# A change to a kernel

A Trainium2 kernel in raw Bass. Each change is traced through the code before it is run; then its result is given, and at the end why.

## The inputs

The reference program's inputs, by name, type and shape:

~~~text
x: float32 [8, 512, 512]
condB_theta: float32 [8]
condB_phi: float32 [8]
itok_B_34_63: int32 [8]
fside_Bx16xSxS_0: float32 [8, 16, 512, 512]
itok_B_0_15: int32 [8]
condB_dt: float32 [8]
mask_Bx1xSxS_bk0: bool [8, 1, 512, 512]
L1_cond_W_ada: float32 [512, 1024]
L1_cond_b_ada: float32 [1024]
L1_cond_Wq: float32 [512, 512]
L1_cond_bq: float32 [512]
L1_cond_Wk: float32 [512, 512]
L1_cond_bk: float32 [512]
L1_cond_Wv: float32 [512, 512]
L1_cond_bv: float32 [512]
L1_cond_Wo: float32 [512, 512]
L1_cond_bo: float32 [512]
L1_cond_W1: float32 [512, 2048]
L1_cond_b1: float32 [2048]
L1_cond_W2: float32 [2048, 512]
L1_cond_b2: float32 [512]
L1_cond_g2: float32 [512]
L1_cond_beta2: float32 [512]
L2_cond_down_W: float32 [128, 512]
L2_cond_down_b: float32 [128]
L2_cond_up_W: float32 [512, 128]
L2_cond_up_b: float32 [512]
L2_cond_expert_W: float32 [16, 128, 128]
L2_cond_expert_b: float32 [16, 128]
L2_cond_domain_emb: float32 [16, 128]
L2_cond_ln_gamma: float32 [512]
L2_cond_ln_beta: float32 [512]
L3_cond_A_grid: float32 [2, 512, 512]
L3_cond_B_grid: float32 [3, 512, 512]
~~~

## The kernel

This version passes the check below. Parts that the changes do not touch are left out, as marked.

~~~python
import math
from contextlib import ExitStack
import concourse.bass as bass
import concourse.mybir as mybir
from concourse.alu_op_type import AluOpType as ALU
ACT = mybir.ActivationFunctionType
F32 = mybir.dt.float32
F32R = mybir.dt.float32r
BF16 = mybir.dt.bfloat16
I32 = mybir.dt.int32
U8 = mybir.dt.uint8
P = 128
S = 512
D = 512
T = S // P
DT = D // P
HEADS = 16
DH = D // HEADS
# ... lines 19 to 23 left out
FT = FF // P
ADP = 128
EXPERTS = 16
# ... lines 27 to 36 left out
def apart(engine, passed):
    engine.sem_inc(passed, 1)
def identity(nc, pool, ident, zeroed):
    nc.gpsimd.memset(ident[:, :], 0.0).then_inc(zeroed, 1)
    pool.wait_ge(zeroed, 1)
    return nc.gpsimd.affine_select(out=ident[:, :], in_=ident[:, :], compare_op=ALU.not_equal, fill=1.0,
                                   base=0, pattern=[[-1, P]], channel_multiplier=1)
def setup(nc, a, cond_dram, bias_dram, w1_dram):
    B = a["x"].shape[0]
    with ExitStack() as ctx:
        def sb(name, shape, dt=F32):
            return ctx.enter_context(nc.sbuf_tensor("su_" + name, shape, dt))
        def sem(name):
            return ctx.enter_context(nc.semaphore("su_" + name))
        ident = sb("ident", [P, P])
# ... lines 52 to 66 left out
        ps_t = ctx.enter_context(nc.psum_tensor("su_ps_t", [P, 512], F32))
        ps_c = ctx.enter_context(nc.psum_tensor("su_ps_c", [P, 2, 512], F32))
        ps_b = ctx.enter_context(nc.psum_tensor("su_ps_b", [P, 512], F32))
# ... lines 70 to 78 left out
        rows_done, stored = sem("rows_done"), sem("stored")
        SMALL = 7
        with nc.Block() as block:
            @block.sync
            def _(sp):
# ... lines 84 to 96 left out
                for i in range(PARTS):
                    sp.wait_ge(w1_rest, i + 1)
                    sp.dma_start(w1_dram[i * TILES:(i + 1) * TILES].rearrange("f p n -> p f n"),
                                 w1_split[i][:, :, :, :, :].rearrange("p f k t n -> p f (k t n)").bitcast(F32)).then_inc(stored, 16)
                sp.wait_ge(rows_done, 2)
                sp.dma_start(cond_dram, cond[:, :]).then_inc(stored, 16)
                sp.dma_start(bias_dram, bias[:, :]).then_inc(stored, 16)
                sp.wait_ge(stored, 32 + 16 * PARTS)
# ... lines 105 to 107 left out
            def _(pool):
                identity(nc, pool, ident, zeroed).then_inc(ident_made, 1)
# ... lines 110 to 158 left out
            def _(pe):
                pe.wait_ge(ident_made, 1)
                pe.wait_ge(waved, 2)
                for t in range(DT):
                    last = nc.tensor.transpose(ps_t[:, t * B:(t + 1) * B], silu[:, t * P:(t + 1) * P], ident[0:B, 0:B])
                last.then_inc(turned, 1)
                pe.wait_ge(turned_out, 1)
                pe.wait_ge(wada_in, 16)
                for c in range(2):
                    for t in range(DT):
                        last = nc.tensor.matmul(ps_c[0:B, c, :], silu_t[:, t, :], w_ada[:, t, c * D:(c + 1) * D],
                                                start=(t == 0), stop=(t == DT - 1))
                last.then_inc(cond_mm, 1)
                pe.wait_ge(wo_in, 48)
                for t in range(DT):
                    last = nc.tensor.matmul(ps_b[:, :], bv[:, t:t + 1].to_broadcast([P, P]), wo[:, t, :],
                                            start=(t == 0), stop=(t == DT - 1))
                last.then_inc(bias_mm, 1)
def attention(nc, a, cond_dram, bias_dram, x1_dram):
    B = a["x"].shape[0]
    with ExitStack() as ctx:
        def sb(name, shape, dt=F32):
            return ctx.enter_context(nc.sbuf_tensor("at_" + name, shape, dt))
        def sem(name):
            return ctx.enter_context(nc.semaphore("at_" + name))
        def bank(name):
            return ctx.enter_context(nc.psum_tensor("at_" + name, [P, 512], F32))
        ident = sb("ident", [P, P])
# ... lines 187 to 203 left out
        xt = [sb(f"xt_{part}", [P, DT, S], F32R) for part in ("hi", "lo")]
        v_sb = sb("v_sb", [P, T, D])
        q_parts = [sb(f"q_{part}", [P, S], F32R) for part in ("hi", "lo")]
        k_parts = [sb(f"k_{part}", [P, S], F32R) for part in ("hi", "lo")]
        KR = 3 * DH
        q_stack = [sb(f"q_stack{i}", [KR, GH, S], F32R) for i in range(2)]
        k_stack = [sb(f"k_stack{i}", [KR, GH, S], F32R) for i in range(2)]
        SLOTS = 4
        RING = SLOTS * GH
        passed = ctx.enter_context(nc.semaphore("at_passed"))
        probs = sb("probs", [P, RING, S])
        probs_t = [sb(f"probs_t{i}", [P, GH, T, P]) for i in range(2)]
        neg_max = [sb(f"neg_max{i}", [P, GH]) for i in range(2)]
        sums = [sb(f"sums{i}", [P, GH]) for i in range(2)]
        spoilt = [sb(f"spoilt{i}", [P, GH]) for i in range(2)]
        recip = [sb(f"recip{i}", [P, GH]) for i in range(2)]
        recip_b = [sb(f"recip_b{i}", [P, P]) for i in range(2)]
        ctx_t = sb("ctx_t", [P, GROUPS, S])
        ps_s = [bank(f"ps_s{i}") for i in range(2)]
        ps_p = [bank(f"ps_p{i}") for i in range(2)]
        ps_x = [bank(f"ps_x{i}") for i in range(2)]
        ps_m = [bank(f"ps_m{i}") for i in range(2)]
        weights_in, zeroed, ident_made, consts = sem("weights_in"), sem("zeroed"), sem("ident_made"), sem("consts")
        raw_in = [sem(f"raw_in{i}") for i in range(3)]
        x_landed, cond_landed, mask_landed = sem("x_landed"), sem("cond_landed"), sem("mask_landed")
        bias_landed = [sem(f"bias_landed{i}") for i in range(SLOTS)]
        mask_made, bias_masked = sem("mask_made"), sem("bias_masked")
        norm_chain, rstd_made, xn_ready, residual_made = sem("norm_chain"), sem("rstd_made"), sem("xn_ready"), sem("residual_made")
        mod_chain = sem("mod_chain")
        rounded, weights_rounded, weights_split = sem("rounded"), sem("weights_rounded"), sem("weights_split")
        stacked = [sem(f"stacked{i}") for i in range(2)]
        job_filled = [sem(f"job_filled{i}") for i in range(2)]
        job_taken = [sem(f"job_taken{i}") for i in range(2)]
        scores_ready, scores_biased, probs_ready = sem("scores_ready"), sem("scores_biased"), sem("probs_ready")
# ... lines 238 to 245 stand in the diff
        JOBS = T + 2 * GROUPS + DT + T
        NJ = JOBS // 2
        BEFORE = JOB_X // 2
        BEHIND = (3, 1)
        PARTS = DT + 2 * GROUPS
        PART_X, PART_Q0 = 2 * (GROUPS - 1), 2 * (GROUPS - 1) + DT
        TURN, TAKE, CONTEXT, SPREAD = 2, 3, 8, 11
        STACKS = 16 * 3 * GH
        MOD = 2 * T
        NORM = 8 * T + 3 * T
        bias_dram_tiles = a["fside_Bx16xSxS_0"].rearrange("b h (p t) k -> b h t p k", t=T)
        def job_q(g):
            return T + 2 * (g - 1)
        def filled(b, n):
            return NJ * (b + 1) + n // 2 + 1
        def slot_q(g):
            return max((g - 1) * T * GH - 2, 0)
        def slot_o(j):
            return (STEPS - T + j) * GH + SPREAD + 3
        ON_POOL = [u for g in range(1, GROUPS) for u in range(slot_q(g), slot_q(g) + 8)]
        STACK_AT = {3: [(0, 0), (0, 1)], 4: [(1, 0)], 5: [(1, 1)], 6: [(2, 0)], 7: [(2, 1)], 10: [(3, 0)], 11: [(3, 1)]}
        SLOT_X = slot_o(0) - 6
        SLOT_Q0, SLOT_K0 = slot_o(0) + 0, slot_o(1) + 1
        with nc.Block() as block:
            @block.sync
            def _(sp):
                for counted in job_taken:
                    sp.sem_inc(counted, BEFORE)
                for counted in [*job_taken, *turned_taken, *stacked, x1_stored, mod_chain, norm_chain]:
                    sp.sem_inc(counted, START)
                def next_inputs(n):
                    sp.dma_start(x_in[:, :, :], a["x"][n].rearrange("(p t) d -> p t d", t=T)).then_inc(x_landed, 16)
                    sp.dma_start(cond[:, :], cond_dram[n].partition_broadcast(P)).then_inc(cond_landed, 16)
                    sp.dma_start(mask_in[:, :, :], a["mask_Bx1xSxS_bk0"][n, 0].rearrange("(p t) k -> p t k", t=T)).then_inc(mask_landed, 16)
# ... lines 280 to 289 left out
                for w, n, landed in ((residual, "Wq", raw_in[0]), (ctx_t, "Wk", raw_in[1]), (v_sb, "Wv", raw_in[2]),
                                     (wo, "Wo", weights_in)):
                    sp.dma_start(w[:, :, :], a["L1_cond_" + n].rearrange("(t p) n -> p t n", p=P)).then_inc(landed, 16)
                sp.dma_start(bq_raw[:, :], a["L1_cond_bq"].rearrange("(t p) -> p t", p=P), allow_slow_non_contiguous=True).then_inc(weights_in, 16)
                sp.dma_start(bk[:, :], a["L1_cond_bk"].rearrange("(t p) -> p t", p=P), allow_slow_non_contiguous=True).then_inc(weights_in, 16)
                sp.dma_start(bo[:, :], bias_dram).then_inc(weights_in, 16)
# ... lines 296 to 311 left out
                sp.wait_ge(x1_stored, START + 16 * B)
            @block.gpsimd
            def _(pool):
                g_ = nc.gpsimd
                identity(nc, pool, ident, zeroed).then_inc(ident_made, 1)
                g_.memset(power[:, :], -0.5).then_inc(ident_made, 1)
                g_.memset(eps[:, :], EPS).then_inc(ident_made, 1)
                def inverse_deviation(n):
                    pool.wait_ge(norm_chain, START + NORM * n + NORM - T)
# ... lines 321 to 323 left out
                    g_.tensor_tensor(rstd[:, :], rstd[:, :], power[:, :], ALU.pow).then_inc(rstd_made, 1)
                def modulate(n, t):
                    if t == 0:
                        pool.wait_ge(norm_chain, START + NORM * n + NORM)
                        pool.wait_ge(rstd_made, n + 1)
# ... lines 329 to 332 left out
                def residual_of(b, t):
                    if t == 0:
                        pool.wait_ge(x1_stored, START + 16 * b)
# ... lines 336 to 358 left out
            def norm_steps(dve, v, n):
                k = [0]
                def link(ins):
                    ins.then_inc(norm_chain, 1)
                    k[0] += 1
                def ready():
                    dve.wait_ge(norm_chain, START + NORM * n + k[0])
# ... lines 366 to 391 left out
                dve.wait_ge(rstd_made, n + 1)
# ... lines 393 to 398 left out
            def _(dve):
                v = nc.vector
                dve.sem_inc(ctx_taken, 2)
# ... lines 402 to 406 left out
                dve.wait_ge(weights_in, 16 * 4)
                v.tensor_scalar(bq[:, :], bq_raw[:, :], DH ** -0.5, None, ALU.mult).then_inc(consts, 1)
                dve.wait_ge(ident_made, 3)
                v.tensor_copy(ident_bf[:, :], ident[:, :]).then_inc(consts, 1)
                dve.wait_ge(norm_chain, START + NORM)
# ... lines 412 to 454 left out
                def take_turned(b, u):
                    s, h = u // GH, u % GH
                    dve.wait_ge(probs_turned, UNITS * b + u + 1 + RING)
                    if h == 1:
                        dve.wait_ge(ctx_ready, STEPS * b + s + 1)
# ... lines 460 to 472 left out
                def take_ctx(b, s):
                    g, t = s // T, s % T
                    dve.wait_ge(recip_copied, STEPS * b + s + 1)
                    v.tensor_tensor(ctx_t[:, g, t * P:(t + 1) * P], ps_x[s % 2][:, 0:P], recip_b[s % 2][:, :],
                                    ALU.mult).then_inc(ctx_taken, 1)
# ... lines 478 to 485 left out
                for i in range(2):
                    dve.wait_ge(job_taken[i], START + NJ - BEHIND[i])
                    dve.sem_inc(job_taken[i], BEHIND[i])
# ... lines 489 to 524 left out
            def _(act):
# ... lines 526 to 554 left out
                def take_turned(b, u):
                    s, h = u // GH, u % GH
                    act.wait_ge(probs_turned, UNITS * b + u + 1 + RING)
                    if h == 0:
                        act.wait_ge(ctx_ready, STEPS * b + s + 1)
                    nc.scalar.copy(probs_t[s % 2][:, h, :, :].rearrange("p t k -> p (t k)"),
                                   ps_p[u % 2][:, :]).then_inc(turned_taken[u % 2], 1)
                def copy_recip(b, s):
                    act.wait_ge(recip_spread, STEPS * b + s + 1)
                    act.wait_ge(ctx_taken, STEPS * b + s + 1)
# ... lines 565 to 572 left out
                with act.Fori(0, B) as b:
# ... lines 574 to 592 left out
                    act.dma_start(x1_dram[b].rearrange("(p t) d -> p t d", t=T), residual[:, :, :]).then_inc(x1_stored, 16)
            @block.tensor
            def _(pe):
                def job(b, n, products, quarters=range(4)):
# ... lines 597 to 600 left out
                    for k in range(share * quarters[0], share * (quarters[-1] + 1)):
                        lhs, rhs = products[k]
                        last = nc.tensor.matmul(ps_m[i][:, :], lhs, rhs, start=(k == 0), stop=(k == len(products) - 1))
                    if quarters[-1] == 3:
                        last.then_inc(job_filled[i], 1)
# ... lines 606 to 629 left out
                def turn(b, u):
# ... lines 631 to 633 left out
                    for t in range(T):
                        last = nc.tensor.transpose(ps_p[u % 2][:, t * P:(t + 1) * P],
                                                   probs[:, u % RING, t:S:T], ident[:, :])
                    last.then_inc(probs_turned, 1)
                def context(b, s, t):
                    g = s // T
                    if t == 0:
                        for i in range(2):
                            pe.wait_ge(turned_taken[i], START + (UNITS // 2) * b + 2 * s + 2)
                        pe.wait_ge(ctx_taken, STEPS * b + s + 1)
                    for h in range(GH):
                        col = g * P + h * DH
                        last = nc.tensor.matmul(ps_x[s % 2][h * DH:(h + 1) * DH, 0:P], v_sb[:, t, col:col + DH],
# ... lines 647 to 649 left out
                    last.then_inc(ctx_ready, 1)
                    pe.wait_ge(recip_ready, STEPS * b + s + 1)
                    for h in range(GH):
                        last = nc.tensor.matmul(ps_x[s % 2][h * DH:(h + 1) * DH, P:2 * P],
                                                recip[s % 2][:, h:h + 1].to_broadcast([P, DH]), ident[:, :],
                                                start=True, stop=True)
                    last.then_inc(recip_spread, 1)
                def turn_x(b, t):
# ... lines 658 to 661 left out
                    for j in range(T):
                        last = nc.tensor.transpose(ps_m[i][:, j * P:(j + 1) * P], xn[:, j, t * P:(t + 1) * P], ident[:, :])
                    last.then_inc(job_filled[i], 1)
# ... lines 665 to 669 left out
                pe.wait_ge(weights_in, 16 * 4)
# ... lines 671 to 673 left out
                pe.sem_inc(probs_turned, RING)
                pe.sem_inc(ctx_ready, 2)
                for i in range(2):
                    pe.sem_inc(job_filled[i], BEFORE)
# ... lines 678 to 681 left out
                for i in range(2):
                    pe.wait_ge(job_filled[i], NJ - BEHIND[i])
                    pe.sem_inc(job_filled[i], BEHIND[i])
                with pe.Fori(0, B) as b:
# ... lines 686 to 689 left out
                    for t in range(slot_o(T - 1) + 1):
# ... lines 691 to 708 left out
                        for j in range(T):
                            if t == slot_o(j):
                                pe.wait_ge(ctx_taken, STEPS * b + STEPS - T + j + 1 + 2)
                                job(b, JOB_O[j], [(ctx_t[:, g, j * P:(j + 1) * P], wo[:, g, :]) for g in range(GROUPS)])
def feed_forward(nc, a, x1_dram, w1_dram, edge_dram, ghost_dram, out_dram):
    B = a["x"].shape[0]
    with ExitStack() as ctx:
        def sb(name, shape, dt=F32):
            return ctx.enter_context(nc.sbuf_tensor("ff_" + name, shape, dt))
        def sem(name):
            return ctx.enter_context(nc.semaphore("ff_" + name))
        def bank(name):
            return ctx.enter_context(nc.psum_tensor("ff_" + name, [P, 512], F32))
        ident = sb("ident", [P, P])
        RING = 4
# ... lines 724 to 732 left out
        expert_b, expert_e = sb("expert_b", [EXPERTS, ADP]), sb("expert_e", [EXPERTS, ADP])
# ... lines 734 to 736 left out
        pick_e, pick_b = sb("pick_e", [EXPERTS, B]), sb("pick_b", [EXPERTS, B])
        shift_all = sb("shift_all", [P, B])
        pick_now, shift_now = sb("pick_now", [P, EXPERTS + 1]), sb("shift_now", [P, 1])
        expert = [sb(f"expert{i}", [P, ADP]) for i in range(2)]
        power, eps = sb("power", [P, T]), sb("eps", [P, T])
        x1 = sb("x1", [P, T, D])
        hidden = x1
        stats, moments, rstd = sb("stats", [P, T, 6]), sb("moments", [P, T, 2]), sb("rstd", [P, T])
        h32 = sb("h32", [P, DT, S])
        ht = [sb(f"ht_{part}", [P, DT, S], F32R) for part in ("hi", "lo")]
        act_t = sb("act_t", [P, RING, S])
        x2 = sb("x2", [P, T, D])
        x2t = sb("x2t", [P, DT, S])
        low = sb("low", [P, S])
        mixed = low
        y = x2
        down, up = act_t[:, 0, :], act_t[:, 1, :].rearrange("p (t n) -> p t n", t=DT)
        experts = x2t[:, :, :].rearrange("p t d -> p (t d)").rearrange("p (e i) -> p e i", e=EXPERTS)
        stats_y, moments_y, rstd_y = sb("stats_y", [P, T, 6]), sb("moments_y", [P, T, 2]), sb("rstd_y", [P, T])
        ps = [bank(f"ps{i}") for i in range(4)]
        acc = [bank(f"acc{i}") for i in range(T)]
        W = D + 2
        edges = sb("edges", [P, 3, 2 * T])
        dts, dt_now = sb("dts", [P, B + 1]), sb("dt_now", [P, 1])
        f = sb("f", [P, T, D])
        q = sb("q", [P, T, W])
        w = sb("w", [P, T, D])
        v0 = sb("v0", [P, T, D])
        v1 = sb("v1", [P, T, D])
        row_up, row_dn = sb("row_up", [P, T + 1, D]), sb("row_dn", [P, T + 1, D])
        cols = sb("cols", [P, T, 2, W])
        total = q[:, :, 1:D + 1]
        chunk = 2 * D // P
        near = sb("near", [P, 2 * T, chunk])
        ghost = sb("ghost", [P, chunk])
        col_p = sb("col_p", [P, T, 2, T])
# ... lines 773 to 782 stand in the diff
        x2_landed, act_used, acc_filled, acc_taken = sem("x2_landed"), sem("act_used"), sem("acc_filled"), sem("acc_taken")
        w1_in = [sem(f"w1_in{i}") for i in range(RING)]
        h_made, h_split = sem("h_made"), sem("h_split")
        w2_in = [sem(f"w2_in{i}") for i in range(4)]
# ... lines 787 to 793 stand in the diff
        JOB_1 = [0] * FT
        JOB_1[EARLY:] = range(FT - EARLY)
        JOB_H = FT - EARLY
        JOB_X = JOB_H + DT
        JOB_1[0], JOB_DOWN, JOB_1[1], JOB_MIX, JOB_1[2] = range(JOB_X + DT, JOB_X + DT + 5)
        JOB_UP = JOB_1[2] + 1
        JOBS = JOB_UP + T
        JOBS += -JOBS % 4
        NJ = JOBS // 4
        EMPTY = range(JOB_UP + T, JOBS)
        def count(b, job):
            return NJ * (b + 1) + job // 4 + 1
        NORM = 3 * T
        Y_NORM = 3 * T
        WEIGHTS = 14
        with nc.Block() as block:
            @block.sync
            def _(sp):
                for counted in [*taken, acc_taken, x2_base, stored, dve_chain, batch_done]:
                    sp.sem_inc(counted, START)
                def load(out, array, **how):
                    sp.dma_start(out, array, **how).then_inc(weights_in, 16)
                def by_rows(array):
                    return array.rearrange("(p t) d -> p t d", t=T)
                sp.dma_start(x1[:, :, :], by_rows(x1_dram[0])).then_inc(x1_landed, 16)
                load(down, a["L2_cond_down_W"])
                load(up, a["L2_cond_up_W"].rearrange("(t p) n -> p t n", p=P))
                load(experts, a["L2_cond_expert_W"].rearrange("e o i -> o e i"))
                load(dom_i[:, :], a["itok_B_0_15"].partition_broadcast(P))
                load(ids[:, :], a["expert_ids"].partition_broadcast(P))
                load(id_col[:, :], a["expert_ids"].rearrange("(e o) -> e o", o=1))
                load(expert_b[:, :], a["L2_cond_expert_b"])
                load(expert_e[:, :], a["L2_cond_domain_emb"])
                for out, n in ((b1, "L1_cond_b1"), (g2, "L1_cond_g2"), (beta2, "L1_cond_beta2"), (down_b, "L2_cond_down_b")):
                    load(out[:, :], a[n].rearrange("(t p) -> p t", p=P), allow_slow_non_contiguous=True)
# ... lines 829 to 844 left out
                def load_grids(n):
                    sp.wait_ge(stored, START + 16 * n)
# ... lines 847 to 870 left out
                def store(n, batch):
                    sp.wait_ge(batch_done, START + n + 1)
                    apart(sp, passed)
                    sp.dma_start(by_rows(out_dram[batch]), total).then_inc(stored, 16)
                with sp.Fori(0, B) as b:
                    following = sp.snap((b + 1) % B)
                    before = sp.snap((b + B - 1) % B)
                    load_grids(b)
                    sp.wait_ge(y_ready, b + 1)
                    apart(sp, passed)
                    sp.dma_start(x2[:, :, :], by_rows(x1_dram[b])).then_inc(x2_landed, 16)
                    for i in range(4):
                        sp.wait_ge(filled[(JOB_H + i) % 4], count(b - 1, JOB_H + i))
                        apart(sp, passed)
                    sp.dma_start(x1[:, :, :], by_rows(x1_dram[following])).then_inc(x1_landed, 16)
                    outer_rows(b)
                    store(b, before)
                load_grids(B)
                outer_rows(B)
                store(B, B - 1)
                sp.wait_ge(stored, START + 16 * (B + 1))
                sp.wait_ge(x1_landed, 16 * B + 16)
            @block.gpsimd
            def _(pool):
                g_ = nc.gpsimd
                identity(nc, pool, ident, zeroed).then_inc(ident_made, 1)
                g_.memset(eps[:, :], EPS).then_inc(ident_made, 1)
                g_.memset(dts[:, 0:1], 0.0).then_inc(ident_made, 1)
                pool.wait_ge(ident_made, 3)
                g_.memset(power[:, :], -0.5).then_inc(eps_chain, 1)
                g_.memset(f[:, :, :], 0.0).then_inc(y_ready, 1)
                def inverse_deviation(n, out, source, ready, chain_before, made):
                    pool.wait_ge(ready, chain_before)
                    pool.wait_ge(eps_chain, n)
                    g_.tensor_tensor(out[:, :], source[:, :, 1], eps[:, :], ALU.add).then_inc(eps_chain, 1)
                    pool.wait_ge(eps_chain, n + 1)
                    g_.tensor_tensor(out[:, :], out[:, :], power[:, :], ALU.pow).then_inc(made, 1)
# ... lines 908 to 914 stand in the diff
                    pool.wait_ge(y_ready, n + 1)
                    g_.tensor_tensor(v1[:, :, :], v1[:, :, :], f[:, :, :], ALU.mult).then_inc(cols_made, 1)
                    g_.tensor_tensor(c0, c0, f[:, :, :], ALU.mult).then_inc(cols_made, 1)
                    pool.wait_ge(cols_made, 6 * n + 2)
                    pool.wait_ge(batch_done, START + n)
                    g_.tensor_tensor(c1, v1[:, :, :], c0, ALU.add).then_inc(cols_made, 1)
                    pool.wait_ge(cols_made, 6 * n + 3)
                    g_.tensor_tensor(c0, v1[:, :, :], c0, ALU.subtract).then_inc(cols_made, 1)
                    pool.wait_ge(cols_made, 6 * n + 4)
                    pool.wait_ge(rows_made, n + 1)
                    g_.tensor_tensor(v1[:, :, :], v0[:, :, :], v1[:, :, :], ALU.add).then_inc(cols_made, 1)
                    pool.wait_ge(cols_made, 6 * n + 5)
                    pool.wait_ge(edge_cols, 2 * n + 2)
                    g_.tensor_tensor(v0[:, :, :], cols[:, :, 0, 2:W], cols[:, :, 1, 0:D], ALU.add).then_inc(cols_made, 1)
                inverse_deviation(1, rstd, moments, norm_chain, 2 * T, rstd_made)
                pool.wait_ge(weights_in, 16 * WEIGHTS)
                with pool.Fori(0, B) as b:
                    base_of_x2(b)
                    inverse_deviation(2 * b + 2, rstd, moments, norm_chain, NORM * b + NORM + 2 * T, rstd_made)
                    stencil_columns(b)
                    pool.wait_ge(filled[(JOB_X + DT - 1) % 4], count(b, JOB_X + DT - 1))
                    g_.tensor_tensor(x2[:, :, :], x2[:, :, :], up_b[:, :].unsqueeze(1).to_broadcast([P, T, D]),
                                     ALU.add).then_inc(x2_base, 1)
                    inverse_deviation(2 * b + 3, rstd_y, moments_y, y_chain, Y_NORM * b + 2 * T, rstd_y_made)
                stencil_columns(B)
            def statistics(dve, v, source, stats, moments, chain, base):
                for t in range(T):
                    v.bn_stats(stats[:, t, :], source[:, t, :]).then_inc(chain, 1)
                dve.wait_ge(chain, base + T)
                apart(dve, passed)
                for t in range(T):
                    v.bn_aggr(moments[:, t, :], stats[:, t, :]).then_inc(chain, 1)
            def normalise(dve, v, out, source, moments, rstd, chain):
                for t in range(T):
                    v.tensor_scalar(out[:, t, :], source[:, t, :], moments[:, t, 0:1], rstd[:, t:t + 1],
                                    ALU.subtract, ALU.mult).then_inc(chain, 1)
            @block.vector
            def _(dve):
                v = nc.vector
                done = [0]
                def then(ins):
                    ins.then_inc(pick_chain, 1)
                    done[0] += 1
                    dve.wait_ge(pick_chain, done[0])
                dve.wait_ge(x1_landed, 16)
                statistics(dve, v, x1, stats, moments, norm_chain, 0)
                dve.wait_ge(rstd_made, 1)
                normalise(dve, v, hidden, x1, moments, rstd, norm_chain)
                dve.wait_ge(weights_in, 16 * WEIGHTS)
                dve.wait_ge(ident_made, 3)
                then(v.tensor_copy(dom_in[:, :], dom_i[:, :]))
                then(v.tensor_scalar(dom[:, :], dom_in[:, :], 0.0, float(EXPERTS - 1), ALU.max, ALU.min))
                then(v.tensor_tensor(valid[:, :], dom[:, :], dom_in[:, :], ALU.is_equal))
                for n in range(B):
                    then(v.tensor_scalar(pick[:, n, 0:EXPERTS], ids[:, :], dom[:, n:n + 1], valid[:, n:n + 1],
                                         ALU.is_equal, ALU.mult))
                then(v.tensor_scalar(pick[:, :, EXPERTS], valid[:, :], -1.0, 1.0, ALU.mult, ALU.add))
                then(v.tensor_scalar(pick_e[:, :], dom[0:EXPERTS, :], id_col[:, :], None, ALU.is_equal))
                then(v.tensor_tensor(pick_b[:, :], pick_e[:, :], valid[0:EXPERTS, :], ALU.mult))
                v.memset(low[:, 0:1], 0.0).then_inc(picked, 1)
                for k in range(6):
# ... lines 976 to 984 stand in the diff
                        dve.wait_ge(filled[job % 4], count(b, job))
                        dve.sem_inc(taken[job % 4], 1)
                for i in range(4):
                    dve.sem_inc(taken[i], len(range(i, JOB_H, 4)))
                def stencil_rows(n, column):
                    k = [0]
                    def link(ins):
                        ins.then_inc(dve_chain, 1)
                        k[0] += 1
                    def ready():
                        dve.wait_ge(dve_chain, START + LINKS * n + k[0])
                    inner = q[:, :, 1:D + 1]
                    dve.wait_ge(y_ready, n + 1)
                    dve.wait_ge(q_in, 16 * n + 16)
                    ready()
                    link(v.tensor_scalar(dt_now[:, :], dts[:, column], 0.5, None, ALU.mult))
                    link(v.tensor_tensor(inner, inner, f[:, :, :], ALU.mult))
                    ready()
                    for out, x0, x1_, x2_ in ((0, 1, 2, 3), (D + 1, D, D - 1, D - 2)):
                        link(v.tensor_tensor(q[:, :, out], q[:, :, x0], q[:, :, x1_], ALU.subtract))
                        ready()
                        link(v.scalar_tensor_tensor(q[:, :, out], q[:, :, out], 3.0, q[:, :, x2_], ALU.mult, ALU.add))
                        ready()
                    slope = row_up[:, 0:T, :]
                    link(v.tensor_tensor(slope, q[:, :, 2:W], q[:, :, 0:D], ALU.subtract))
                    dve.wait_ge(row_grids_in, 32 * n + 32)
                    link(v.tensor_tensor(w[:, :, :], w[:, :, :], f[:, :, :], ALU.mult))
                    link(v.tensor_tensor(v0[:, :, :], v0[:, :, :], f[:, :, :], ALU.mult))
                    ready()
                    link(v.scalar_tensor_tensor(w[:, :, :], slope, -0.5, w[:, :, :], ALU.mult, ALU.add))
                    ready()
                    link(v.tensor_tensor(row_up[:, 0:T, :], v0[:, :, :], w[:, :, :], ALU.subtract))
                    link(v.tensor_tensor(row_dn[:, 1:T + 1, :], v0[:, :, :], w[:, :, :], ALU.add))
                    ready()
                    v.sem_inc(rows_made, 1)
                    dve.wait_ge(cols_made, 6 * n + 4)
                    for c, (out, first) in enumerate(((0, 1), (D + 1, D + 1 - T))):
                        link(v.tensor_tensor(col_p[:, :, :, :], cols[:, :, :, first:first + T],
                                             edges[:, c, :].rearrange("p (a k) -> p a k", a=2).unsqueeze(1).to_broadcast([P, T, 2, T]),
                                             ALU.mult))
                        ready()
                        v.tensor_reduce(cols[:, :, 1 - c, out], col_p[:, :, :, :], mybir.AxisListType.XY,
# ... lines 1027 to 1034 left out
                    dve.wait_ge(cols_made, 6 * n + 6)
# ... lines 1036 to 1038 left out
                    dve.wait_ge(shifted, 32 * n + 32)
                    dve.wait_ge(rows_in, 32 * n + 32)
                    link(v.tensor_tensor(total, row_up[:, 1:T + 1, :], row_dn[:, 0:T, :], ALU.add))
                    ready()
                    link(v.scalar_tensor_tensor(total, total, dt_now[:, :], v0[:, :, :], ALU.mult, ALU.add))
                    ready()
                    v.tensor_scalar(total, total, 0.0, None, ALU.max).then_inc(batch_done, 1)
                    dve.wait_ge(batch_done, START + n + 1)
                    dve.sem_inc(dve_chain, 1)
                    assert k[0] + 1 == LINKS, k[0]
                def rest_of_h(b):
                    for t in range(DT):
                        dve.wait_ge(h_made, 2 * DT * (b + 1) + 2 * t + 2)
                        v.tensor_tensor(ht[1][:, t, :], h32[:, t, :], ht[0][:, t, :].bitcast(F32),
                                        ALU.subtract).then_inc(h_split, 1)
                rest_of_h(-1)
                skip(-1, [*range(JOB_X, JOB_X + DT), JOB_DOWN, JOB_MIX, *range(JOB_UP, JOBS)])
                dve.wait_ge(small_in, 32)
                dve.wait_ge(consts, 32)
                with dve.Fori(0, B) as b:
                    def take(job):
                        dve.wait_ge(filled[job % 4], count(b, job))
                        return ps[job % 4][:, :]
                    E = (EXPERTS + 3) * b
                    v.tensor_copy(pick_now[:, :], pick[:, bass.ds(b, 1), :].rearrange("p o e -> p (o e)")).then_inc(expert_chain, 1)
                    v.tensor_copy(shift_now[:, :], shift_all[:, bass.ds(b, 1)]).then_inc(expert_chain, 1)
                    dve.wait_ge(expert_chain, E + 2)
                    v.tensor_scalar(expert[0][:, :], ident[:, :], pick_now[:, EXPERTS:EXPERTS + 1], None,
                                    ALU.mult).then_inc(expert_chain, 1)
                    for e in range(EXPERTS):
                        dve.wait_ge(expert_chain, E + 3 + e)
                        v.scalar_tensor_tensor(expert[(e + 1) % 2][:, :], experts_t[:, e, :], pick_now[:, e:e + 1],
                                               expert[e % 2][:, :], ALU.mult, ALU.add).then_inc(expert_chain, 1)
                    dve.wait_ge(x1_landed, 16 * b + 32)
                    statistics(dve, v, x1, stats, moments, norm_chain, NORM * b + NORM)
# ... lines 1074 to 1080 stand in the diff
                    rest_of_h(b)
                    for t in range(1, DT, 2):
                        v.tensor_copy(x2t[:, t, :], take(JOB_X + t)).then_inc(taken[(JOB_X + t) % 4], 1)
                    v.tensor_scalar(mixed[:, :], take(JOB_MIX), shift_now[:, :], None, ALU.add).then_inc(taken[JOB_MIX % 4], 1)
                    dve.wait_ge(x2_base, START + b + 1)
                    for t in range(T):
                        v.tensor_tensor(y[:, t, :], take(JOB_UP + t), x2[:, t, :], ALU.add).then_inc(taken[(JOB_UP + t) % 4], 1)
                    for t in range(T):
                        dve.wait_ge(taken[(JOB_UP + t) % 4], START + count(b, JOB_UP + t))
                    skip(b, EMPTY)
                    statistics(dve, v, y, stats_y, moments_y, y_chain, Y_NORM * b)
                    dve.wait_ge(rstd_y_made, b + 1)
                    normalise(dve, v, y, y, moments_y, rstd_y, y_chain)
                    dve.wait_ge(y_chain, Y_NORM * b + Y_NORM)
                    v.tensor_tensor(y[:, :, :], y[:, :, :], gamma[:, :].unsqueeze(1).to_broadcast([P, T, D]),
                                    ALU.mult).then_inc(gamma_done, 1)
                    dve.wait_ge(gamma_done, b + 1)
                    v.tensor_tensor(f[:, :, :], y[:, :, :], beta[:, :].unsqueeze(1).to_broadcast([P, T, D]),
                                    ALU.add).then_inc(y_ready, 1)
                stencil_rows(B, slice(B, B + 1))
            @block.scalar
            def _(act):
                act.wait_ge(weights_in, 16 * WEIGHTS)
                def take(b, job):
                    act.wait_ge(filled[job % 4], count(b, job))
                    return ps[job % 4][:, :]
                def turned(b):
                    act.wait_ge(h_split, DT * (b + 1))
                    for t in range(DT):
                        source = take(b, JOB_H + t)
                        for out in (h32, ht[0]):
                            nc.scalar.activation(out[:, t, :], source, ACT.Identity, scale=g2[:, t:t + 1],
                                                 bias=beta2[:, t:t + 1]).then_inc(h_made, 1)
                        act.wait_ge(h_made, 2 * DT * (b + 1) + 2 * t + 2)
                        act.sem_inc(taken[(JOB_H + t) % 4], 1)
                def activated(b, n, k):
                    act.wait_ge(act_used, FT * n + k + 1)
                    nc.scalar.activation(act_t[:, k % RING, :], take(b, JOB_1[k]), ACT.Gelu_apprx_sigmoid,
                                         bias=b1[:, k:k + 1]).then_inc(taken[JOB_1[k] % 4], 1)
                    act.dma_start(w1[:, k % RING, :, :, :].bitcast(F32), w1_dram[(k + RING) % FT]).then_inc(w1_in[k % RING], 16)
                turned(-1)
                for k in range(EARLY):
                    activated(-1, 0, k)
                with act.Fori(0, B) as b:
                    for k in range(EARLY, FT):
                        activated(b, b, k)
                    turned(b)
                    for t in range(0, DT, 2):
                        nc.scalar.copy(x2t[:, t, :], take(b, JOB_X + t)).then_inc(taken[(JOB_X + t) % 4], 1)
                    activated(b, b + 1, 0)
                    nc.scalar.activation(low[:, :], take(b, JOB_DOWN), ACT.Gelu,
                                         bias=down_b[:, 0:1]).then_inc(taken[JOB_DOWN % 4], 1)
                    activated(b, b + 1, 1)
                    activated(b, b + 1, 2)
                for i in range(RING):
# ... lines 1136 to 1155 stand in the diff
                def until_taken(b, job, n):
                    for k in range(max(job, job + n - 4), job + n):
                        pe.wait_ge(taken[k % 4], START + count(b, k))
                def product(b, job, pairs):
                    free(b, job)
                    for k, (lhs, rhs) in enumerate(pairs):
                        last = nc.tensor.matmul(ps[job % 4][:, :], lhs, rhs, start=(k == 0), stop=(k == len(pairs) - 1))
                    last.then_inc(filled[job % 4], 1)
                def first_product(b, n, k):
                    pe.wait_ge(w1_in[k % RING], 16 * (FT // RING * n + k // RING + 1))
                    product(b, JOB_1[k], [(w1[:, k % RING, i, t, :], ht[j][:, t, :])
                                          for t in range(DT) for i, j in ((0, 0), (0, 1), (1, 0))])
                def turn(b, job, source):
                    for t in range(DT):
                        free(b, job + t)
                        for j in range(T):
                            last = nc.tensor.transpose(ps[(job + t) % 4][:, j * P:(j + 1) * P],
                                                       source[:, j, t * P:(t + 1) * P], ident[:, :])
                        last.then_inc(filled[(job + t) % 4], 1)
                def skip(b, jobs):
                    for job in jobs:
                        free(b, job)
                        pe.sem_inc(filled[job % 4], 1)
                for i in range(4):
# ... lines 1180 to 1185 stand in the diff
                skip(-1, [JOB_DOWN])
                first_product(-1, 0, 1)
                skip(-1, [JOB_MIX])
                first_product(-1, 0, 2)
                skip(-1, range(JOB_UP, JOBS))
                with pe.Fori(0, B) as b:
                    for i in range(FT):
                        if i + EARLY < FT:
                            first_product(b, b, i + EARLY)
                        pe.wait_ge(w2_in[i * 4 // FT], 16)
                        until_taken(b - 1 if i < EARLY else b, JOB_1[i], 1)
                        if i == 0:
                            pe.wait_ge(acc_taken, START + T * b)
                        for j in range(T):
                            last = nc.tensor.matmul(acc[j][:, :], act_t[:, i % RING, j * P:(j + 1) * P], w2[:, i, :],
                                                    start=(i == 0), stop=(i == FT - 1))
                            if i == FT - 1:
                                last.then_inc(acc_filled, 1)
                        if i < FT - 1:
                            last.then_inc(act_used, 1)
                    pe.wait_ge(norm_chain, NORM * (b + 1) + NORM)
                    turn(b, JOB_H, hidden)
                    pe.wait_ge(acc_filled, T * b + T)
                    pe.sem_inc(act_used, 1)
                    pe.wait_ge(acc_taken, START + T * b + T)
                    turn(b, JOB_X, x2)
                    pe.wait_ge(h_split, DT * (b + 2))
                    first_product(b, b + 1, 0)
                    until_taken(b, JOB_X, DT)
                    product(b, JOB_DOWN, [(down_t[:, t, :], x2t[:, t, :]) for t in range(DT)])
                    first_product(b, b + 1, 1)
                    until_taken(b, JOB_DOWN, 1)
                    pe.wait_ge(expert_chain, (EXPERTS + 3) * b + EXPERTS + 3)
                    product(b, JOB_MIX, [(expert[EXPERTS % 2][:, :], low[:, :])])
                    first_product(b, b + 1, 2)
# ... lines 1221 to 1238 left out
def program(nc, a, out_dram):
    B = a["x"].shape[0]
# ... lines 1241 to 1261 left out
~~~

## The check

Each version is built for the chip and then run in the instruction-level simulator with its race detector on. The run must end, and the outputs must be finite and agree with the reference within bounds. A version can fail by a data race, a semaphore race, a deadlock, NaN or inf, wrong values, a read of memory that it has not written, or a refusal by the build. The simulator fills memory that was never written with NaN and refuses most reads of bytes that still belong to an earlier tile.

## Change 1, to the kernel above

~~~diff
--- before.py
+++ after.py
@@ -238,8 +238,7 @@
         probs_turned = sem("probs_turned")
         turned_taken = [sem(f"turned_taken{i}") for i in range(2)]
         recip_made, recip_ready, recip_spread, recip_copied = sem("recip_made"), sem("recip_ready"), sem("recip_spread"), sem("recip_copied")
-        spoil_chain = sem("spoil_chain")
-        ctx_ready, ctx_taken, x1_made, x1_stored = sem("ctx_ready"), sem("ctx_taken"), sem("x1_made"), sem("x1_stored")
+        ctx_ready, ctx_taken, x1_stored = sem("ctx_ready"), sem("ctx_taken"), sem("x1_stored")
         JOB_V, JOB_X = 0, T + 2 * (GROUPS - 1)
         JOB_O = [JOB_X + DT + k for k in (0, 2, 4, 5)]
         JOB_Q0, JOB_K0 = JOB_X + DT + 1, JOB_X + DT + 3
@@ -773,10 +772,10 @@
         weights_in, zeroed, ident_made = sem("weights_in"), sem("zeroed"), sem("ident_made")
         pick_chain, picked, consts = sem("pick_chain"), sem("picked"), sem("consts")
         setup_mm, setup_taken = sem("setup_mm"), sem("setup_taken")
-        x1_landed, norm_chain, rstd_made, hidden_ready = sem("x1_landed"), sem("norm_chain"), sem("rstd_made"), sem("hidden_ready")
+        x1_landed, norm_chain, rstd_made = sem("x1_landed"), sem("norm_chain"), sem("rstd_made")
         filled = [sem(f"filled{i}") for i in range(4)]
         taken = [sem(f"taken{i}") for i in range(4)]
-        x1_base, expert_chain = sem("x1_base"), sem("expert_chain")
+        x2_biased, expert_chain = sem("x2_biased"), sem("expert_chain")
         x2_base, y_chain, rstd_y_made, y_ready = sem("x2_base"), sem("y_chain"), sem("rstd_y_made"), sem("y_ready")
         passed = sem("passed")
         eps_chain, gamma_done = sem("eps_chain"), sem("gamma_done")
@@ -787,7 +786,7 @@
         small_in, q_in, row_grids_in, col_grids_in = sem("small_in"), sem("q_in"), sem("row_grids_in"), sem("col_grids_in")
         rows_made, rows_out, near_in = sem("rows_made"), sem("rows_out"), sem("near_in")
         ghost_made, ghost_out, rows_in, shifted = sem("ghost_made"), sem("ghost_out"), sem("rows_in"), sem("shifted")
-        cols_made, neighbours_made, batch_done, stored = sem("cols_made"), sem("neighbours_made"), sem("batch_done"), sem("stored")
+        cols_made, batch_done, stored = sem("cols_made"), sem("batch_done"), sem("stored")
         dve_chain, edge_cols = sem("dve_chain"), sem("edge_cols")
         LINKS = 20
         EARLY = 3
@@ -908,7 +907,7 @@
                 def base_of_x2(b):
                     pool.wait_ge(x2_landed, 16 * b + 16)
                     g_.tensor_tensor(x2[:, :, :], x2[:, :, :], b2[:, :].unsqueeze(1).to_broadcast([P, T, D]),
-                                     ALU.add).then_inc(x1_base, 1)
+                                     ALU.add).then_inc(x2_biased, 1)
                 def stencil_columns(n):
                     c0, c1 = cols[:, :, 0, 1:D + 1], cols[:, :, 1, 1:D + 1]
                     pool.wait_ge(col_grids_in, 32 * n + 32)
@@ -976,9 +975,9 @@
                     out = [down_t[:, :, :], up_t[:, :].rearrange("p (t n) -> p t n", t=DT)] + \
                           [experts_t[:, 4 * i:4 * i + 4, :] for i in range(4)]
                     dve.wait_ge(setup_mm, k + 1)
-                    v.tensor_copy(out[k], ps[k % 4][:, :].rearrange("p (t n) -> p t n", t=4)).then_inc(setup_taken, 1)
+                    v.tensor_copy(out[k], acc[k % T][:, :].rearrange("p (t n) -> p t n", t=4)).then_inc(setup_taken, 1)
                 dve.wait_ge(setup_mm, 7)
-                v.tensor_copy(shift_all[:, :], ps[2][:, 0:B]).then_inc(setup_taken, 1)
+                v.tensor_copy(shift_all[:, :], acc[2][:, 0:B]).then_inc(setup_taken, 1)
                 dve.wait_ge(setup_taken, 7)
                 def skip(b, jobs):
                     for job in jobs:
@@ -1074,7 +1073,7 @@
                     dve.wait_ge(rstd_made, b + 2)
                     normalise(dve, v, hidden, x1, moments, rstd, norm_chain)
                     stencil_rows(b, bass.ds(b, 1))
-                    dve.wait_ge(x1_base, b + 1)
+                    dve.wait_ge(x2_biased, b + 1)
                     for t in range(T):
                         dve.wait_ge(acc_filled, T * b + t + 1)
                         v.tensor_tensor(x2[:, t, :], acc[t][:, :], x2[:, t, :], ALU.add).then_inc(acc_taken, 1)
@@ -1136,20 +1135,7 @@
                     act.wait_ge(w1_in[i], 16 * (1 + B * FT // RING + (1 if i < EARLY else 0)))
             @block.tensor
             def _(pe):
-                pe.wait_ge(weights_in, 16 * WEIGHTS)
                 pe.wait_ge(ident_made, 1)
-                for k in range(6):
-                    if k >= 4:
-                        pe.wait_ge(setup_taken, k - 3)
-                    for i in range(4):
-                        source = down[:, i * P:(i + 1) * P] if k == 0 else up[:, i, :] if k == 1 else experts[:, 4 * (k - 2) + i, :]
-                        last = nc.tensor.transpose(ps[k % 4][:, i * P:(i + 1) * P], source, ident[:, :])
-                    last.then_inc(setup_mm, 1)
-                pe.wait_ge(picked, 1)
-                pe.wait_ge(setup_taken, 3)
-                nc.tensor.matmul(ps[2][:, 0:B], expert_b[:, :], pick_b[:, :], start=True, stop=False)
-                nc.tensor.matmul(ps[2][:, 0:B], expert_e[:, :], pick_e[:, :], start=False, stop=True).then_inc(setup_mm, 1)
-                pe.wait_ge(setup_taken, 7)
                 pe.sem_inc(act_used, RING)
                 def free(b, job):
                     pe.wait_ge(taken[job % 4], START + count(b, job) - 1)
@@ -1180,6 +1166,19 @@
                     pe.sem_inc(filled[i], len(range(i, JOB_H, 4)))
                 pe.wait_ge(norm_chain, NORM)
                 turn(-1, JOB_H, hidden)
+                pe.wait_ge(weights_in, 16 * WEIGHTS)
+                for k in range(6):
+                    if k >= 4:
+                        pe.wait_ge(setup_taken, k - 3)
+                    for i in range(4):
+                        source = down[:, i * P:(i + 1) * P] if k == 0 else up[:, i, :] if k == 1 else experts[:, 4 * (k - 2) + i, :]
+                        last = nc.tensor.transpose(acc[k % T][:, i * P:(i + 1) * P], source, ident[:, :])
+                    last.then_inc(setup_mm, 1)
+                pe.wait_ge(picked, 1)
+                pe.wait_ge(setup_taken, 3)
+                nc.tensor.matmul(acc[2][:, 0:B], expert_b[:, :], pick_b[:, :], start=True, stop=False)
+                nc.tensor.matmul(acc[2][:, 0:B], expert_e[:, :], pick_e[:, :], start=False, stop=True).then_inc(setup_mm, 1)
+                pe.wait_ge(setup_taken, 7)
                 skip(-1, range(JOB_X, JOB_X + DT))
                 pe.wait_ge(h_split, DT)
                 first_product(-1, 0, 0)
~~~

### Trace

1. The diff, in order, without judgement.
 - Attention: the declarations of `spoil_chain` and `x1_made` go; `ctx_ready`, `ctx_taken` and `x1_stored` stay.
 - Feed-forward: `hidden_ready` goes.
 - Feed-forward: `x1_base` becomes `x2_biased`, in its declaration, in the increment in `base_of_x2` and in the wait of the vector loop.
 - Feed-forward: `neighbours_made` goes.
 - Vector setup: the six `tensor_copy` reads move from `ps[k % 4]` to `acc[k % T]`, and the shift read from `ps[2][:, 0:B]` to `acc[2][:, 0:B]`.
 - Tensor setup: the wait on `weights_in`, six groups of transposes, the two shift matmuls and their waits leave the head of the block. They return after `turn(-1, JOB_H, hidden)`, with `acc` banks in place of `ps` banks.

2. Removed and renamed semaphores. Does a printed line still name `spoil_chain`, `x1_made`, `hidden_ready`, `neighbours_made` or `x1_base`? None does. Parts of attention and feed-forward are left out, so use there cannot be seen. For `x2_biased`, `base_of_x2(b)` adds one per trip and the vector side waits `b + 1`: trip 0 needs 1, the last needs B. The pairing is the old one under another name.

3. Operands of the moved setup. T = 512 // 128 = 4, so `acc` has four banks [128, 512] F32. For k = 0..5 the bank is 0, 1, 2, 3, 0, 1, the same index as `k % 4`. Each group writes four blocks of 128 columns, 512 fp32 = 2 KiB, one bank. TensorE may write PSUM and VectorE may read it, with one PSUM input per copy. The shapes are legal.

4. Reuse of `acc` within the setup. For k = 4 the wait is `setup_taken` >= 1 and copy 0 has freed bank 0; for k = 5 it is >= 2 and copy 1 has freed bank 1. The shift matmuls on bank 2 wait for `setup_taken` >= 3, so copy 2 is done. The main loop first writes `acc` after `pe.wait_ge(setup_taken, 7)`. Bank sharing closes on those waits.

5. Waits that left the head of the tensor block: `weights_in`, `setup_taken` k - 3, `picked`, `setup_taken` 3 and `setup_taken` 7. Does `turn(-1, JOB_H, hidden)` now read something unready? It reads `hidden` and `ident`. `hidden` is guarded by `pe.wait_ge(norm_chain, NORM)` with NORM = 12: four `bn_stats`, four `bn_aggr`, four `normalise` writes on the vector engine. Those precede its setup code and need only `x1_landed` and `rstd_made`. `pe.wait_ge(ident_made, 1)` stays for `ident`. The data of the turn is ready.

6. Next, what the turn needs besides data. Each t starts with `free(b, job + t)`, which is `pe.wait_ge(taken[job % 4], START + count(b, job) - 1)`. For b = -1, `count(-1, job)` = NJ * 0 + job // 4 + 1, so the wait is `taken[job % 4]` >= START + job // 4.

7. Who increments `taken` before this point?
 - The sync engine: `sp.sem_inc(counted, START)`, giving START on all four.
 - The vector engine: `dve.sem_inc(taken[i], len(range(i, JOB_H, 4)))`.
 - The scalar engine in `turned(-1)`: `act.sem_inc(taken[(JOB_H + t) % 4], 1)`, after a `take` of that job.
 - Later `skip` and take lines on the vector engine, all behind its setup.
 
 In the lines printed nothing else raises it.

8. Numbers. FF is defined in a left-out line, so JOB_H = FT - EARLY is kept general, with FT = 16 only as an illustration. There JOB_H = 13. Job 13 needs `taken[1]` >= START + 3, and `len(range(1, 13, 4))` = 3 supplies exactly that. Job 14 needs `taken[2]` >= START + 3, job 15 `taken[3]` >= START + 3, and job 16 `taken[0]` >= START + 4, where `len(range(0, 13, 4))` = 4. In general, for any JOB_H >= 1 job JOB_H + 3 has a quotient of at least 1, so at least one of the four waits needs the vector increment. `JOB_1[EARLY:] = range(FT - EARLY)` and the loop over `i + EARLY < FT` assume FT above EARLY = 3.

9. Where does the vector increment stand? Its queue runs: norms, `then(...)` links, `memset(low...)` with `picked`, and `for k in range(6)` with `dve.wait_ge(setup_mm, k + 1)`. Then come `dve.wait_ge(setup_mm, 7)`, the shift copy and `dve.wait_ge(setup_taken, 7)`. Only after these comes `dve.sem_inc(taken[i], ...)`. So the increment needs `setup_mm` = 7.

10. Who raises `setup_mm`? Only `last.then_inc(setup_mm, 1)` and the shift matmul on the tensor engine, both now behind `turn(-1, JOB_H, hidden)`. The tensor engine holds in `free` with `taken` at START, and the vector engine holds at `setup_mm` >= 1 with the value 0. Each waits on the other. Before the change the setup stood first on the tensor queue, which broke the circle.

11. Can the scalar increment fill in for the missing ones? With JOB_H = 13 it waits in `take(-1, 13)` for `filled[1]` >= 4. `pe.sem_inc(filled[i], len(range(i, JOB_H, 4)))` gives 3 and the fourth comes from the turn itself, so no increment arrives. Even for a small JOB_H, the four jobs fall on four different indices, so a scalar increment for one job cannot release another. The first `act.wait_ge(h_split, DT * 0)` is met at 0, so it changes nothing.

12. Could the queue get past the wait? The Trainium skill's PSUM page says matmuls start and complete in program order, and its TensorE page limits the reorder to weight loads pulled ahead. The setup transposes cannot overtake a blocked wait. The other engines do not help: the pool waits on `x2_landed`, and the sync loop on `filled` and other later counts.

13. Remaining places. `rest_of_h(-1)` and the vector `skip(-1, ...)` sit behind the stuck setup. The tensor `skip(-1, range(JOB_X, ...))` sits behind the moved block. Neither is reached. No new access to memory is reached before the hang, since the moved transposes never issue.

14. Weighing. The circle between `taken` (needed by the turn) and `setup_mm` (needed by the vector engine before it credits `taken`) holds on every schedule. The `acc` reuse and the rename are sound, and the deleted names are unreferenced in print. The forecast is a deadlock at the start of the feed-forward stage.

Verdict before the run: it deadlocks (chance of passing: 3 in 100).

### Result

The version deadlocked.

~~~text
DeadlockException: Deadlock detected!
simulate(): machine quiescent with 50 timeline(s) still parked — deadlock:
  core 0 I-3885: parked on SemWait { wait: SyncWait { sync_type: semaphore, id: 192, ant_name: Some("ff_act_used"), wait_mode: sem_ge_imm, wait_value: Some(5), wait_reg: None }, receive_overhead_ns: 0 }
  core 0 I-4036: parked on SemWait { wait: SyncWait { sync_type: semaphore, id: 191, ant_name: Some("ff_x2_landed"), wait_mode: sem_ge_reg, wait_value: None, wait_reg: Some("Pool_tmp_4033") }, receive_overhead_ns: 35 }
  core 0 I-4165: parked on SemWait { wait: SyncWait { sync_type: semaphore, id: 169, ant_name: Some("ff_setup_mm"), wait_mode: sem_ge_imm, wait_value: Some(1), wait_reg: None }, receive_overhead_ns: 7 }
  core 0 I-4580: parked on SemWait { wait: SyncWait { sync_type: semaphore, id: 175, ant_name: Some("ff_filled1"), wait_mode: sem_ge_imm, wait_value: Some(4), wait_reg: None }, receive_overhead_ns: 8 }
[cut]
~~~

## Trying a fix

Step 10 found it: ff_setup_mm at 1 is the vector wait, and ff_filled1 at 4 is step 11's scalar take. Tensor's taken wait falls in the cut. The vector engine's initial taken credit must precede its weights and setup waits, keeping the early turn.

~~~diff
--- before.py
+++ after.py
@@ -960,4 +960,6 @@
                 dve.wait_ge(rstd_made, 1)
                 normalise(dve, v, hidden, x1, moments, rstd, norm_chain)
+                for i in range(4):
+                    dve.sem_inc(taken[i], len(range(i, JOB_H, 4)))
                 dve.wait_ge(weights_in, 16 * WEIGHTS)
                 dve.wait_ge(ident_made, 3)
@@ -984,6 +986,4 @@
                         dve.wait_ge(filled[job % 4], count(b, job))
                         dve.sem_inc(taken[job % 4], 1)
-                for i in range(4):
-                    dve.sem_inc(taken[i], len(range(i, JOB_H, 4)))
                 def stencil_rows(n, column):
                     k = [0]
~~~

The turn now gets its credits without setup_mm, and its totals are unchanged. The ps banks are free because setup uses acc. The scalar take can then proceed, while act_t and x2t are overwritten only behind setup. The remaining risk is an ordering in left-out lines, including the one likely behind the act_used wait for 5, or a semaphore race that the hang hid. Every printed increment still follows its waits, so a pass is expected. Chance of passing: 90 in 100.

The patched version passed the check.

The run confirms that the earlier credit breaks the cycle; it was not run on a chip. This cures the fault and gives up no part of the change. "must precede its weights and setup waits" asks too much: only the `setup_mm` waits need the credit ahead of them, while placing it before `weights_in` keeps the turn from waiting for the weights. The forecast's reading of the `act_used` wait guessed at left-out lines.

## Why change 1 failed

The rule is in the code: a wait needs an increment that does not itself depend on that wait. Before the change, setup at the head of the tensor queue let the vector engine reach its late credit. A chip would hang too, since the Trainium skill's hang page names an unsatisfiable set of semaphore waits as a cause; not run.

The trace in hindsight. Steps 8 to 10 decided it, and the message settles step 8's illustrative JOB_H = 13, which rested on a left-out line.

Step 7 overstates "nothing else raises it": `activated` also increments `taken[JOB_1[k] % 4]`, but behind `turned(-1)` on the scalar queue, so the cycle stands.

Step 5 overstates "need only `x1_landed` and `rstd_made`": `statistics` also waits for `norm_chain` at 4, which its own four `bn_stats` supply.

Step 12 has no support for placing the sync engine in its loop. The message shows an immediate wait for `act_used` at 5, which no printed line issues. It likely stands in left-out sync lines ahead of the loop, and the cycle does not rest on it.

The patched version bears out the `acc` reuse and the rename as far as this check goes.

To carry over. When a block of producers moves later on one engine's queue, take each wait now ahead of it and follow the needed increment back through the other engine's queue, bulk `sem_inc` credits included, to see whether it sits behind a wait on the moved block.
